# A change to a kernel

A Trainium2 kernel in raw Bass. Each change is traced through the code before it is run; then its result is given, and at the end why.

## The inputs

From the reference program:

~~~python
kernel_name = 'mk_gps_d2_gnn_r16_015d8a'
~~~

The reference program's inputs, by name, type and shape:

~~~text
x: float32 [6250, 256]
src: int32 [100000]
dst: int32 [100000]
edge_weight: float32 [100000]
L0_gnn_W1: float32 [256, 512]
L0_gnn_b1: float32 [512]
L0_gnn_W2: float32 [512, 256]
L0_gnn_b2: float32 [256]
L0_mix_Wq: float32 [256, 256]
L0_mix_Wk: float32 [256, 256]
L0_mix_Wv: float32 [256, 256]
L0_mix_Wm: float32 [256, 256]
L0_mix_W1: float32 [512, 512]
L0_mix_W2: float32 [512, 256]
L0_mix_g1: float32 [256]
L0_mix_b1: float32 [256]
L0_mix_g2: float32 [256]
L0_mix_b2: float32 [256]
L0_ffn_router_w: float32 [32, 256]
L0_ffn_router_b: float32 [32]
L0_ffn_W1: float32 [32, 256, 64]
L0_ffn_b1: float32 [32, 64]
L0_ffn_W2: float32 [32, 64, 256]
L0_ffn_b2: float32 [32, 256]
L1_gnn_weight: float32 [256, 256]
L1_mix_Wq: float32 [4, 256, 256]
L1_mix_Wk: float32 [4, 256, 256]
L1_mix_Wv: float32 [4, 256, 256]
L1_mix_Wo: float32 [4, 256, 256]
L1_mix_bo: float32 [4, 256]
L1_mix_ln1_g: float32 [4, 256]
L1_mix_ln1_b: float32 [4, 256]
L1_mix_W1: float32 [4, 256, 1024]
L1_mix_b1: float32 [4, 1024]
L1_mix_W2: float32 [4, 1024, 256]
L1_mix_b2: float32 [4, 256]
L1_mix_ln2_g: float32 [4, 256]
L1_mix_ln2_b: float32 [4, 256]
L1_ffn_router_w1: float32 [256, 128]
L1_ffn_router_b1: float32 [128]
L1_ffn_router_w2: float32 [128, 6]
L1_ffn_router_b2: float32 [6]
L1_ffn_expert_w1: float32 [6, 256, 256]
L1_ffn_expert_b1: float32 [6, 256]
L1_ffn_expert_w2: float32 [6, 256, 256]
L1_ffn_expert_b2: float32 [6, 256]
L1_ffn_expert_w3: float32 [6, 256, 256]
L1_ffn_expert_b3: float32 [6, 256]
~~~

## The kernel

This version passes the check below. Parts that the changes do not touch are left out, as marked.

~~~python
from contextlib import ExitStack
import concourse.bass as bass
from concourse import mybir
from concourse.alu_op_type import AluOpType as ALU
F32 = mybir.dt.float32
BF16 = mybir.dt.bfloat16
I32 = mybir.dt.int32
U32 = mybir.dt.uint32
ACT = mybir.ActivationFunctionType
AX = mybir.AxisListType
N, D, E = 6250, 256, 100000
T = 125
NT = N // T
CH = 2 * T
NC = N // CH
NP = (NC + 1) // 2
P = 128
EM = E // P
EC = EM + 1
LAST = E - P * EM
STRIP = 14
# ... lines 22 to 24 left out
NG = (E + NT * (GR - 1)) // GR
NS = 2 * NG
# ... lines 27 to 34 left out
ROUND = 12582912.0
GUESS = 0x5F3759DF
MASKED = 1e30
SECOND = 1024.0
PADDING = 1 << 24
HIGH = (SECOND / 2 - 0.5, 1.0 / SECOND)
# ... lines 41 to 98 left out
class Steps:
    def __init__(self, sem, names, total=NC, base=0):
        self.sem, self.count, self.made = sem, {}, base
# ... lines 102 to 135 left out
class Stages:
    def __init__(self, sem, engine):
        self.sem, self.base, self.names, self.ahead = sem, {}, {}, {}
        self.phase, self.next, self.begun = None, 0, 0
        at = 0
# ... lines 141 to 147 left out
    def done(self, phase, stage, i, s=1):
        names, early = self.names[phase], self.ahead[phase]
        if stage in early:
            if first(i):
                return self.sem, self.base[phase] + 2 * early.index(stage) + s + 1
            i = i - 1
        at = self.base[phase] + 2 * len(early) + 2 * names.index(stage) + s + 1
        return self.sem, i * (2 * len(names)) + at
    def add(self, phase, stage, slots, s=None):
# ... lines 157 to 165 left out
        if stage not in early and len(slots) == 1:
# ... lines 167 to 171 left out
        if stage not in early and len(slots) == 1 and set(names[self.next // 2:]) <= set(early):
# ... lines 173 to 176 left out
    def all(self, phase):
        return self.sem, self.base[phase]
class Transfers:
    def __init__(self, sems, phases):
        self.sems, self.phases = sems, phases
    def done(self, phase, i, s):
        before = self.phases.index(phase) * (NP - s)
        return self.sems[s], 16 * i + 16 * (before + 1)
# ... lines 185 to 217 left out
def first(i):
    return isinstance(i, int) and i == 0
def build(nc, a, out):
    ctx = ExitStack()
    with ctx:
        def sb(name, shape, dt=F32):
            return ctx.enter_context(nc.sbuf_tensor("sb_" + name, shape, dt))
# ... lines 225 to 231 left out
        xT_d, qT_d = (dram(n, [NC, 128, 2 * CH]) for n in ("xT", "qT"))
        sorted_d = [dram(f"sorted{e}", [128 * NS, 2]) for e in range(2)]
# ... lines 234 to 236 left out
        free_all = sb("FREE", [128, NT * (D + 1)])
        SUM = [x[0:T, :].rearrange("p (t n) -> p t n", n=D + 1) for x in (state_all, free_all)]
# ... lines 239 to 245 stand in the diff
        rows = sb("rows", [128, RING, D + 1])
        onehot = work["TM"][:, :, :].rearrange("p s n -> p (s n)")[:, 0:RING * T].rearrange("p (u n) -> p u n", n=T)
        srec = sb("srec", [128, NS, 2])
        row_of = sb("row_of", [128, NS])
        gblk = sb("gblk", [1, 2, NG], I32)
        order = sb("order", [1, NT], I32)
# ... lines 252 to 257 left out
        iota_b = sb("iota_b", [P, NT])
# ... lines 259 to 282 left out
        col_at, at = {}, 0
# ... lines 284 to 308 left out
        PSUMS = bank[6:8]
# ... lines 310 to 323 left out
        KSB, rowC = W1[0:T, 3584:3840], W1[0:T, 3840:4096]
        KD, CN, CNT = (HT[:, 0, 2 * n:2 * n + 2, 0:128] for n in range(3))
        select = W1[0:NEXP, 0:1024].bitcast(BF16)
        OHT = W1[0:NEXP, 1024:1024 + 2 * CH].rearrange("p (s n) -> p s n", s=2)
        OHM = W1[0:NEXP, 1536:1536 + CH].bitcast(BF16).rearrange("p (s n) -> p s n", s=2)
        bexp0 = W1[0:NEXP, 2048:2048 + D]
        flat = [HT[:, s, :, :].rearrange("p b n -> p (b n)") for s in range(2)]
        ZA = [x.rearrange("p (s t n) -> p s t n", s=2, t=2) for x in
              (VT[:, :, :, :, :].rearrange("p s t k n -> p (s t k n)"), flat[1][0:T, 0:4 * (D + 2)])]
# ... lines 333 to 337 left out
        w1_exp = [W1[:, 0:512 * NEXP1].rearrange("p (e k n) -> p e k n", e=NEXP1, k=2)] + [
            free_all[:, 512 * NEXP1 * m:512 * NEXP1 * (m + 1)].rearrange("p (e k n) -> p e k n", e=NEXP1, k=2)
            for m in range(2)]
        bexp1 = W1[0:NEXP1, 512 * NEXP1:512 * NEXP1 + D]
        w1_rh, w1_router = part(W0, 512, 2, 128), part(W0, 768, 1, NEXP1)
        spare, taken = srec[:, :, :].rearrange("p t c -> p (t c)"), [0]
        def carve(n, of=128):
            taken[0] += n
            assert taken[0] <= 2 * NS
# ... lines 347 to 365 left out
        exp_of, in_of = (carve(NX, 1).bitcast(I32) for _ in range(2))
# ... lines 367 to 376 left out
        GW, GX = (free_all[0:T, 1024 * 9 + 8 * NT * n:1024 * 9 + 8 * NT * (n + 1)].rearrange("p (t e) -> p t e", t=NT)
# ... lines 378 to 380 left out
        def xs(n, w=1):
            return free_all[:, n * EC:(n + w) * EC]
        src_i, dst_i, ew = xs(0).bitcast(I32), xs(1).bitcast(I32), xs(2)
        pos = [xs(3).bitcast(U32), free_all[:, 8192:8192 + EC].bitcast(U32)]
        rec = [xs(4, 2), free_all[:, 8192 + EC:8192 + 3 * EC]]
        assert 7 * EC <= 8192
# ... lines 387 to 392 stand in the diff
        def strip(n, w=STRIP + 1):
            at = 8 * EC + 3 * NG + 7 * NT + 128 + NT * (STRIP + 1) * n
# ... lines 395 to 452 left out
        sort_step = sem("sort_step")
# ... lines 454 to 457 left out
        def all_scattered(e):
            return [(scattered[e][h], 16 * ((EC - h + FLYING - 1) // FLYING)) for h in range(FLYING)]
# ... lines 460 to 471 left out
        def hold(engine):
            engine.nop(nofuse=True)
        def enter(engine, phase):
# ... lines 475 to 484 left out
            if phase == "A1.0":
                for steps_done in (c0_pe, c0_act, c0_dve):
                    wait(engine, steps_done.end())
                for sems in (x2_stored, xn1_stored):
                    for j in (NC - 2, NC - 1):
                        wait(engine, moved(sems, j))
        def enter_c1(engine):
# ... lines 492 to 498 left out
            engine.wait_ge(row_free, RING + 2 * NS)
# ... lines 500 to 509 left out
                                "cleared"]}
# ... lines 511 to 523 stand in the diff
        FIRST_FIELDS = FIRST_COUNTED + 4
        FIRST_GROUPED = FIRST_FIELDS + 9
        FIRST_BASED = FIRST_GROUPED + 2
# ... lines 527 to 538 stand in the diff
            if c == (FIRST_COLUMNS, 0)[e]:
                return PLACED_AT[e]
# ... lines 541 to 543 left out
        def _(sp):
# ... lines 545 to 554 left out
            for dst, source in edges:
                sp.dma_start(dst[0:LAST, EM:EC], source[P * EM:E].rearrange("(p c) -> p c", c=1))\
# ... lines 557 to 569 left out
            def load_a0(i, slots):
                for s in slots:
                    if not first(i):
                        wait(sp, dve_done.done("A0", "z", i - 1, s))
                    sp.dma_start(XC[s], tiles(a["x"])[:, bass.ds(4 * i + 2 * s, 2), :])\
                        .then_inc(x_loaded.sems[s], 16)
            def store_a0(i, slots):
                for s in slots:
                    wait(sp, dve_done.done("A0", "z", i, s))
                    sp.dma_start(tiles(xn0_d)[:, bass.ds(4 * i + 2 * s, 2), :], ZT[s])\
                        .then_inc(z_stored.sems[s], 16)
                for s in slots:
                    wait(sp, act_done.done("A0", "zT", i, s))
                    sp.dma_start(xT_d[bass.ds(2 * i + s, 1), :, :].rearrange("u p (k n) -> p (u k) n", k=2), FT[s])\
                        .then_inc(f_stored.sems[s], 16)
                for s in slots:
                    wait(sp, dve_done.done("A0", "q", i, s))
                    sp.dma_start(tiles(q0_d)[:, bass.ds(4 * i + 2 * s, 2), :], QT[s])\
# ... lines 588 to 594 left out
            def load_b0(i, slots):
                for s in slots:
                    if not first(i):
                        wait(sp, pe_done.done("B0", "qT", i - 1, s))
                    sp.dma_start(QT[s], tiles(q0_d)[:, bass.ds(4 * i + 2 * s, 2), :])\
# ... lines 600 to 628 left out
            sp.wait_ge(sort_step, PLACED_AT[0] + BLOCKS[0])
# ... lines 630 to 639 left out
            def store_c0(j, into, source, sems):
                for t, b in enumerate(blocks_of(j)):
                    sp.dma_start(tiles(into)[:, bass.ds(b, 1), :], source[j % 2][:, t:t + 1, :]).then_inc(sems[j % 2], 16)
# ... lines 643 to 645 left out
            for j in range(-1, NC + 1):
# ... lines 647 to 657 left out
                if j == NC - 1:
                    wait(sp, c0_pe.done("g", NC - 1))
                    load_l1(0)
            for n in range(LAYERS):
# ... lines 662 to 677 left out
                def load_b1(i, slots, phase=f"B1.{n}"):
# ... lines 679 to 683 left out
                    if phase == f"B1.{LAYERS - 1}":
                        for s in slots:
                            if not first(i):
                                wait(sp, dve_done.done(phase, "xa", i - 1, s))
                            sp.dma_start(XC[s], tiles(x2_d)[:, bass.ds(4 * i + 2 * s, 2), :]).then_inc(x2_read.sems[s], 16)
# ... lines 689 to 714 left out
            def load_tile(t):
                at = sp.value_load(in_of[0:1, t:t + 1], min_val=0, max_val=NEXP1 * CAP_TILES - 1)
                sp.dma_start(XB[t % XRING].rearrange("p u n -> p (u n)").rearrange("p (t n) -> p t n", t=1),
                             by_tile(zs_d)[:, bass.ds(at, 1), :]).then_inc(tile_loaded[t % XRING], 16)
# ... lines 719 to 734 left out
            sp.wait_ge(out_stored, 16 * NC)
        @block.gpsimd
        def _(pool):
# ... lines 738 to 772 left out
            def scatter(e, c):
                if columns_placed(e, c):
                    pool.wait_ge(sort_step, columns_placed(e, c))
# ... lines 776 to 782 left out
            def gather(e, table, t):
                pool.wait_ge(row_free, e * NS + t + 1)
# ... lines 785 to 816 left out
            pool.wait_ge(row_free, RING + NS)
            pool.dma_start(srec[:], sorted_d[1].rearrange("(p t) c -> p t c", p=128)).then_inc(srec_loaded[1], 16)
            wait(pool, c0_pe.end())
            nc.gpsimd.memset(free_all[0:T, :], 0.0).then_inc(sums_zeroed, 1)
# ... lines 821 to 856 left out
        def _(act):
# ... lines 858 to 912 left out
            def body_c0(j):
# ... lines 914 to 921 left out
                def turned(stage, into):
                    if 0 <= c < NC:
                        wait(act, c0_pe.done(stage, c))
                        move(into[c % 2], pfeat(PC[0])).then_inc(*c0_act.add(stage, c))
# ... lines 926 to 1019 left out
            def relu_tile(t, stage, into, source, m):
                wait(act, x_pe.done(stage, t))
# ... lines 1022 to 1024 left out
                ins.then_inc(*x_act.add(stage, t))
# ... lines 1026 to 1041 left out
        def _(dve):
            def self_wait(phase, stage, i, s=1):
                wait(dve, dve_done.done(phase, stage, i, s))
# ... lines 1045 to 1052 left out
            def norm(phase, i, slots, source, pre="", ready=None):
# ... lines 1054 to 1063 left out
                for s in slots:
                    self_wait(phase, pre + "stats", i, s)
                    for t in range(2):
                        if t == 0:
                            hold(dve)
# ... lines 1069 to 1077 left out
            def normed(s, dst, x, t):
                return nc.vector.tensor_scalar(dst[:, t, :], x[:, t, :], MV[:, s, t, 0:1], RY[:, s, t:t + 1],
                                               ALU.subtract, ALU.mult)
            def state(i, s):
                return XM[:, bass.ds(4 * i + 2 * s, 2), :]
            for x, pad in ((src_i, PADDING), (dst_i, PADDING), (ew, 0.0)):
                nc.vector.memset(x[:, EM:EC], pad).then_inc(edges_padded, 1)
# ... lines 1085 to 1093 left out
            def steps(count):
                count = [count]
                def step(ins):
                    ins.then_inc(sort_step, 1)
                    count[0] += 1
                    dve.wait_ge(sort_step, count[0])
                return step
# ... lines 1101 to 1103 left out
            def blocks_of_keys(step, key):
                step(nc.vector.tensor_copy(keyf, key))
                step(nc.vector.tensor_scalar(blk, keyf, float((T - 1) / 2), 1.0 / T, ALU.subtract, ALU.mult))
                step(nc.vector.tensor_scalar(blk, blk, ROUND, ROUND, ALU.add, ALU.subtract))
            def halves_of_blocks(step):
                step(nc.vector.tensor_scalar(half, blk, 0.5, 0.5, ALU.subtract, ALU.mult))
                step(nc.vector.tensor_scalar(half, half, ROUND, ROUND, ALU.add, ALU.subtract))
                step(nc.vector.scalar_tensor_tensor(odd, half, -2.0, blk, ALU.mult, ALU.add))
# ... lines 1112 to 1126 stand in the diff
                blocks_of_keys(step, src_i)
                nc.vector.scalar_tensor_tensor(f0, blk, float(-T), keyf, ALU.mult, ALU.add).then_inc(lanes_made, 1)
                dve.wait_ge(lanes_made, 1)
                halves_of_blocks(step)
                for k in range(NT // 2):
                    dve.wait_ge(sort_step, FIRST_READY - NT // 2 + max(k - 1, 0))
                    nc.vector.scalar_tensor_tensor((is_b, scan)[k % 2], half, iota_b[:, k:k + 1], step_of,
                                                   ALU.is_equal, ALU.mult, accum_out=packed[:, k:k + 1])\
                        .then_inc(sort_step, 1)
                dve.wait_ge(sort_step, FIRST_READY)
                step = steps(FIRST_READY)
                decode_counts(step)
                step(nc.vector.tensor_copy(scan, dst_i))
                step(nc.vector.scalar_tensor_tensor(f0, scan, 128.0, f0, ALU.mult, ALU.add))
                step(nc.vector.tensor_copy(f1, ew))
                step(nc.vector.memset(tmp, 0.0))
            def decode_counts(step):
                pairs_of = tot.rearrange("p (k u) -> p k u", u=2)
                first_of, second_of = (pairs_of[:, :, u:u + 1].rearrange("p k u -> p (k u)") for u in range(2))
                both_of = packed[:, 0:NT // 2]
# ... lines 1147 to 1159 stand in the diff
                own = strip_is[:, :, 1:STRIP + 1]
                lanes = iota_b[:].rearrange("p (b u) -> p b u", u=1).to_broadcast([P, NT, STRIP])
                for n in range(STRIPS):
                    columns = slice(STRIP * n, STRIP * (n + 1))
                    if n:
                        step(nc.vector.tensor_copy(strip_is[:, :, 0], strip_sums[:, :, STRIP]))
                    else:
                        step(nc.vector.tensor_scalar(strip_is[:, :, 0], base, -1.0, None, ALU.add))
                    step(nc.vector.tensor_tensor(own, blk[:, columns].rearrange("p (u c) -> p u c", u=1)
                                                 .to_broadcast([P, NT, STRIP]), lanes, ALU.is_equal))
                    step(nc.vector.tensor_tensor_scan(strip_sums.rearrange("p b c -> p (b c)"),
                                                      strip_keep.rearrange("p b c -> p (b c)"),
# ... lines 1172 to 1178 stand in the diff
                masks.append(strip_is.rearrange("p b c -> p (b c)")[:, 0:EC - FIRST_COLUMNS])
                counts = [x[:, columns] for x in (scan, lane)]
                done = {}
                def after(*marks):
                    dve.wait_ge(sort_step, max([FIRST_REST] + [done[x] for x in marks if x in done]))
                def mark(ins, *of):
                    ins.then_inc(sort_step, 1)
                    done[of] = FIRST_REST + len(done) + 1
                for b in range(NT + 2):
                    if b < NT:
                        after(("copy", b - 4))
                        mark(nc.vector.tensor_scalar(masks[b % 4], blk[:, columns], iota_b[:, b:b + 1], None, ALU.is_equal),
                             "is", b)
                    if 0 <= b - 1 < NT:
                        after(("is", b - 1), ("copy", b - 3))
                        mark(nc.vector.tensor_tensor_scan(counts[(b - 1) % 2], masks[(b - 1) % 4], tmp[:, columns],
                                                          strip_sums[:, b - 1, STRIP:STRIP + 1], ALU.add, ALU.add),
                             "scan", b - 1)
                    if 0 <= b - 2:
                        after(("scan", b - 2), ("copy", b - 3))
# ... lines 1199 to 1226 stand in the diff
                step(nc.vector.memset(start, 0.0))
                step(nc.vector.tensor_scalar(gr, TOT, *to_groups, ALU.mult, ALU.add))
                step(nc.vector.tensor_scalar(gr, gr, ROUND, ROUND, ALU.add, ALU.subtract))
                step(nc.vector.tensor_scalar(grT[:], TOTT, *to_groups, ALU.mult, ALU.add))
                step(nc.vector.tensor_scalar(grT[:], grT[:], ROUND, ROUND, ALU.add, ALU.subtract))
                step(nc.vector.scalar_tensor_tensor(key_row, gr, 64.0, iota_b[:], ALU.mult, ALU.add))
                step(nc.vector.scalar_tensor_tensor(keyT[:], grT[:], 64.0, iota_p[0:NT, :], ALU.mult, ALU.add))
                step(nc.vector.tensor_scalar(is_lower[0:NT, :], key_row[0:NT, :], keyT[:], None, ALU.is_gt))
                step(nc.vector.tensor_copy(gr_wide, grT[:].to_broadcast([NT, 128])))
# ... lines 1236 to 1261 stand in the diff
                step(nc.vector.tensor_tensor(endT[:], baseT[:], grT[:], ALU.add))
                step(nc.vector.tensor_tensor(endT[:], endT[:], lastT[:], ALU.add))
                step(nc.vector.tensor_scalar(begun, iota_g, baseT[:], None, ALU.is_ge))
                step(nc.vector.scalar_tensor_tensor(within, iota_g, endT[:], begun, ALU.is_ge, ALU.subtract))
                if e == 0:
                    step(nc.vector.tensor_scalar(placed_at[0:NT, :], iota_b[0:NT, :], rankT[:], None, ALU.is_equal))
                dve.wait_ge(sort_sums, 3 * e + 3)
# ... lines 1269 to 1280 stand in the diff
            sort_first_strips()
# ... lines 1282 to 1293 left out
                    normed(s, ZT[s], XC[s], 1).then_inc(*dve_done.add("A0", "z", slots, s))
# ... lines 1295 to 1301 stand in the diff
                        .then_inc(*dve_done.add("A0", "kmin", slots, s))
# ... lines 1303 to 1313 left out
                for s in slots:
# ... lines 1315 to 1317 left out
                    elif not first(i):
# ... lines 1319 to 1325 stand in the diff
                if phase == "A0":
# ... lines 1327 to 1329 left out
                    for k in range(2):
                        ins = nc.vector.scalar_tensor_tensor(CN[:, k, :], CTX[:, k, 0:128], float(N), blocks[:],
# ... lines 1332 to 1343 left out
                nc.vector.memset(RUN[:], LOWEST)
# ... lines 1345 to 1351 stand in the diff
            nc.vector.tensor_tensor(rowB[:], rowB[:], rowC, ALU.add).then_inc(degree_step, 1)
# ... lines 1353 to 1375 left out
            def body_b0(i, slots, after):
                norm("B0", i, slots, lambda s: ptok(PB[s]), ready=lambda s: wait(dve, pe_done.done("B0", "msg", i, s)))
                for s in slots:
                    normed(s, TM[s], ptok(PB[s]), 0)
# ... lines 1380 to 1386 stand in the diff
                    if not first(i):
# ... lines 1388 to 1390 left out
                for s in slots:
# ... lines 1392 to 1398 stand in the diff
                    normed(s, TM[s], ptok(PA[s]), 0)
# ... lines 1400 to 1404 left out
                for s in slots:
                    self_wait("B0", "og", i, s)
# ... lines 1407 to 1415 stand in the diff
            def one_hots(turn):
                dve.wait_ge(row_free, turn * RING + (NS + RING))
                lanes = srec[:, bass.ds(turn * RING, RING), 0:1].to_broadcast([128, RING, T])
                nc.vector.tensor_tensor(onehot, iota_t[:].rearrange("p (u n) -> p u n", u=1).to_broadcast([128, RING, T]),
                                        lanes, ALU.is_equal).then_inc(onehot_made, RING)
            def add_groups(e, turn, g0, g1):
                for g in range(g0, g1):
                    b = dve.value_load(gblk[0:1, e, bass.ds(turn * GROUPS + g, 1)], min_val=0, max_val=NT - 1)
                    dve.wait_ge(row_free, turn * RING + (e * NS + RING + 2 * g + 2))
                    dve.wait_ge(group_added, turn * GROUPS + (e * NG + 2 + g))
                    sums = SUM[e][:, bass.ds(b, 1), :]
# ... lines 1427 to 1438 left out
            def add_sums(phase, i, slots):
                for s in slots:
# ... lines 1441 to 1443 left out
                    nc.vector.tensor_tensor(KT[s], ZT[s], SUM[1][:, bass.ds(4 * i + 2 * s, 2), 0:D], ALU.add)\
                        .then_inc(*dve_done.add(phase, "h", slots, s))
            def take_records(e):
                dve.wait_ge(srec_loaded[e], 16)
                count = [4 * e]
                def step(ins):
                    ins.then_inc(srec_taken, 1)
                    count[0] += 1
                    dve.wait_ge(srec_taken, count[0])
                word = srec[:, :, 0:1].rearrange("p t u -> p (t u)")
                step(nc.vector.tensor_scalar(row_of[:], word, 62.0, 1.0 / 128, ALU.subtract, ALU.mult))
                step(nc.vector.tensor_scalar(row_of[:], row_of[:], ROUND, ROUND, ALU.add, ALU.subtract))
                step(nc.vector.scalar_tensor_tensor(word, row_of[:], -128.0, word, ALU.mult, ALU.add))
                step(nc.vector.tensor_copy(row_of[:].bitcast(U32), row_of[:]))
            def make_one_hots(g):
                for u in range(2 * g, 2 * g + 2):
                    if u < NS:
                        dve.wait_ge(row_free, u + 1)
                        nc.vector.tensor_scalar(onehot[:, u % RING, :], iota_t[:], srec[:, u, 0:1], srec[:, u, 1:2],
                                                ALU.is_equal, ALU.mult).then_inc(onehot_made, 1)
            def add_group(g):
# ... lines 1465 to 1467 left out
                sums = SUM[0][:, bass.ds(b, 1), :]
                nc.vector.tensor_tensor(sums, sums, PSUMS[g % 2][0:T, 0:D + 1].rearrange("p (u n) -> p u n", u=1),
                                        ALU.add).then_inc(group_added, 1)
            def of_block(b):
                return XM[:, bass.ds(b, 1), :].rearrange("p u n -> p (u n)")
            def norm_c0(pre, j, sources):
# ... lines 1474 to 1478 left out
                hold(dve)
# ... lines 1480 to 1490 left out
            def normed_c0(s, t, dst, x):
                return nc.vector.tensor_scalar(dst, x, MV[:, s, t, 0:1], RY[:, s, t:t + 1], ALU.subtract, ALU.mult)
            def body_c0(j):
                c, q = j + 1, j - 1
                chain, ends = 0 <= c < NC, 0 <= q < NC
# ... lines 1496 to 1501 left out
                            make_one_hots(g + LEAD)
# ... lines 1503 to 1508 stand in the diff
                    wait(dve, moved(xn0_loaded, c))
# ... lines 1510 to 1515 left out
                if ends:
                    was = blocks_of(q)
                    wait(dve, c0_pe.done("out", q))
                    if chain:
                        wait(dve, c0_pe.done("hT", c))
                    elif q >= 2:
# ... lines 1522 to 1526 left out
                    wait(dve, c0_dve.done("x2", q))
# ... lines 1528 to 1533 stand in the diff
                        wait(dve, moved(xn1_stored, q - 2))
# ... lines 1535 to 1539 left out
                    hold(dve)
                    norm_c0("p", q, [ZT[s][:, t, :] for t in range(2)])
                    for t in range(2):
# ... lines 1543 to 1549 stand in the diff
                    for t in range(2):
                        ins = nc.vector.tensor_tensor(of_block(at[t]), XC[s][:, t, :], ptok(PC[1])[:, t, :], ALU.add)
                    ins.then_inc(*c0_dve.add("x1", c))
                    wait(dve, c0_dve.done("x1", c))
# ... lines 1554 to 1566 stand in the diff
                                            PC[1][0:T, 0:2 * NEXP].rearrange("p (t e) -> p t e", t=2),
                                            rowR[:].rearrange("p (u e) -> p u e", u=1).to_broadcast([T, 2, NEXP]),
                                            ALU.add).then_inc(*c0_dve.add("logit", c))
                    wait(dve, c0_dve.done("logit", c))
                    hold(dve)
# ... lines 1572 to 1575 left out
                    hold(dve)
# ... lines 1577 to 1582 left out
                    for t in range(2):
                        ins = nc.vector.tensor_scalar(OH[:, s, t, :], iota32[:], IXF[:, s, t, 0:1], None, ALU.is_equal)
                    ins.then_inc(*c0_dve.add("one", c))
                units(7)
                if chain:
# ... lines 1588 to 1592 left out
            take_records(0)
            for g in range(LEAD):
# ... lines 1595 to 1600 stand in the diff
                    def after(stage, i=j):
                        wait(dve, a1_dve[n].done(stage, i))
# ... lines 1603 to 1607 left out
                    if slots:
# ... lines 1609 to 1620 left out
                        nc.vector.tensor_tensor(AL[:], RUN[:], NM[:], ALU.subtract)\
                            .then_inc(*a1_dve[n].add("drop", j))
                    for s in slots_of(j + 1):
                        if j >= 1:
                            wait(dve, a1_pe[n].done("ctx", j - 1))
                        for t in range(2):
                            b = 4 * (j + 1) + 2 * s + t
                            ins = nc.vector.tensor_scalar(ZA[(j + 1) % 2][:, s, t, 0:D], XM[:, b, :], MVA[:, b, 0:1],
                                                          DY[:, b:b + 1], ALU.subtract, ALU.mult)
# ... lines 1630 to 1637 left out
                    for s in slots:
# ... lines 1639 to 1641 left out
                        nc.vector.tensor_tensor(heads(QT[s]), heads(ptok(PA[s])), per_head(s), ALU.subtract)\
# ... lines 1643 to 1685 left out
                def begin_b1(i, slots, phase=f"B1.{n}"):
# ... lines 1687 to 1694 left out
                    norm(phase, i, slots, lambda s: state(i, s),
                         ready=lambda s: (self_wait(phase, "bo", i, s), hold(dve)))
# ... lines 1697 to 1777 left out
            def body_c1(j):
                def made(stage, ins, n=j):
                    ins.then_inc(*c1_dve.add(stage, n))
                    wait(dve, c1_dve.done(stage, n))
# ... lines 1782 to 1837 left out
                if j >= 0:
# ... lines 1839 to 1842 left out
                    wait(dve, c1_pe.done("rank", j))
                    made("at", nc.vector.tensor_tensor(
                        AT[:, 0:n], PSUMS[1][0:T, 0:8 * n].rearrange("p (t e) -> p t e", t=n),
                        CAPS.rearrange("p (u e) -> p u e", u=1).to_broadcast([T, n, 8]), ALU.add))
# ... lines 1847 to 1849 left out
                    made("pos", nc.vector.tensor_reduce(POSF[:, at:at + n], PROD[:, 0:n], AX.X, ALU.add))
                    made("index", nc.vector.tensor_copy(POS[:, at:at + n], POSF[:, at:at + n]))
                    made("add", nc.vector.tensor_reduce(ADD, PAIR[:, 0:n].rearrange("p t e -> p e t"), AX.X, ALU.add))
# ... lines 1853 to 1856 left out
            def step(name, ins):
                ins.then_inc(route_step, 1)
                counts[0] += 1
                assert ROUTE_STEPS[counts[0] - 1] == name
                dve.wait_ge(route_step, counts[0])
# ... lines 1862 to 1885 left out
            def place_results():
                placed_so_far = [0]
                def place(ins):
                    ins.then_inc(y_placed, 1)
                    placed_so_far[0] += 1
                    dve.wait_ge(y_placed, placed_so_far[0])
# ... lines 1892 to 1906 left out
            def take_weights(t, m):
                if t >= 2:
                    wait(dve, x_pe.done("ab"[m], t - 2))
                nc.vector.tensor_copy(WX[m][t % 2].rearrange("p k (u n) -> p u k n", u=1),
                                      w1_exp[m][:, bass.ds(of_tile[t], 1), :, :]).then_inc(*x_dve.add(f"w{m}", t))
            def place_gates():
                def wide8(x):
                    return x.rearrange("p (t u) -> p t u", u=1).to_broadcast([T, NT, 8])
                def place(n, ins):
                    ins.then_inc(gates_placed, 1)
                    dve.wait_ge(gates_placed, n)
# ... lines 1918 to 1923 left out
            for b in range(-2, NX + 1):
# ... lines 1925 to 1927 left out
                if t < NX:
# ... lines 1929 to 1932 left out
                    nc.vector.tensor_copy(BIAS[:, t % XRING], biases[:, :, bass.ds(e, 1), :])\
# ... lines 1934 to 1943 left out
            for j in range(NC):
# ... lines 1945 to 1957 left out
        def _(pe):
# ... lines 1959 to 1980 left out
            def sort_counts(e):
                pe.wait_ge(sort_step, COUNTED_AT[e])
# ... lines 1983 to 1986 left out
                pe.wait_ge(sort_step, GROUPED_AT[e])
                nc.tensor.matmul(PSUMS[1][:, 0:NT], gr_wide, is_lower[0:NT, :], start=True, stop=True)
                nc.tensor.matmul(PSUMS[1][0:NT, 64:65], is_lower[0:NT, :], grT[:], start=True, stop=True)
# ... lines 1990 to 1996 stand in the diff
                                           start=True, stop=True)
                ins.then_inc(sort_sums, 1)
            def sum_groups(e, turn, g0, g1):
                for u in range(2 * g0, 2 * g1):
                    pe.wait_ge(gathered[u], turn * 16 + (16 * (e * NS // RING + 1)))
                    pe.wait_ge(onehot_made, turn * RING + (e * NS + u + 1))
# ... lines 2003 to 2054 left out
            def add_context(dst, s):
                for k in range(2):
                    for t in range(2):
                        ins = nc.tensor.matmul(dst[:, 256 * k:256 * k + 129], KT[s][:, t, 128 * k:128 * k + 128],
                                               VT[:, s, t, k, :], start=(t == 0), stop=(t == 1))
# ... lines 2060 to 2125 left out
            def body_c0(j):
                c = j + 1
                ffn, chain = 0 <= j < NC, 0 <= c < NC
# ... lines 2129 to 2248 left out
            for n in range(LAYERS):
# ... lines 2250 to 2299 left out
                def body_b1(i, slots, after, phase=f"B1.{n}", begin_next=begin_b1):
# ... lines 2301 to 2313 left out
                    def down(p, stage):
                        for s in slots:
# ... lines 2316 to 2318 left out
                            tokens(ptok(PA[s]), HT[:, s], w1_down, 2 * p, 2 * p + 2, p == 0, p == 3)\
                                .then_inc(*pe_done.add(phase, stage, slots, s))
# ... lines 2321 to 2342 left out
            def body_c1(j):
# ... lines 2344 to 2360 left out
                if j >= 0:
                    n = 2 * len_of(j)
                    wait(pe, c1_dve.done("pair", j))
                    rank = PSUMS[1][0:T, 0:8 * n].rearrange("p (t e) -> p t e", t=n)
# ... lines 2365 to 2368 left out
                    nc.tensor.matmul(rank, ones[0:T, 0:T], ACC.rearrange("p (u e) -> p u e", u=1).to_broadcast([T, n, 8]),
                                     start=False, stop=True, skip_group_check=True).then_inc(*c1_pe.add("rank", j))
# ... lines 2371 to 2490 left out
~~~

## The check

Each version is built for the chip and then run in the instruction-level simulator with its race detector on. The run must end, and the outputs must be finite and agree with the reference within bounds. A version can fail by a data race, a semaphore race, a deadlock, NaN or inf, wrong values, a read of memory that it has not written, or a refusal by the build. The simulator fills memory that was never written with NaN and refuses most reads of bytes that still belong to an earlier tile.

## Change 1, to the kernel above

~~~diff
--- before.py
+++ after.py
@@ -239,7 +239,8 @@
         XM = SUM[0][:, :, 0:D]
         MVA = sb("MVA", [T, NT, 2])
         work = {n: sb("work_" + n, [128, 2, 512]) for n in ("XC", "ZT", "QT", "KT", "TM", "FT", "QF")}
-        VT = sb("VT", [T, 2, 2, 2, 129])
+        VT_all = sb("VT", [128, 2, 2, 2, 129])
+        VT = VT_all[0:T, :, :, :, :]
         HT = sb("HT", [128, 2, 8, CH])
         W0 = sb("W0", [128, 2048])
         W1 = sb("W1", [128, 4096])
@@ -387,6 +388,11 @@
         keyf, blk, is_b, scan, rank, start, lane, tmp = (state_all[:, n * EC:(n + 1) * EC] for n in range(8))
         half, odd, step_of = keyf, lane, start
         iota_g, begun, within = (state_all[0:NT, n:n + NG] for n in range(8 * EC, 8 * EC + 3 * NG, NG))
+        blk_kept, at_kept = W1[:, 2304:2304 + EC], W1[:, 2304 + EC:2304 + 2 * EC]
+        kept = free_all[:, 8192 + 3 * EC:8192 + 5 * EC].rearrange("p (n c) -> p n c", n=2)
+        is_kept = [kept[:, n, :] for n in range(2)]
+        counts_kept = [VT_all[:, :, :, :, :].rearrange("p s t k n -> p (s t k n)")[:, 0:EC], free_all[:, 8192:8192 + EC]]
+        base_kept = sb("base_kept", [128, NT])
         tot, gr, key_row, base, packed, is_lower, placed_at = (
             state_all[:, n:n + NT] for n in range(8 * EC + 3 * NG, 8 * EC + 3 * NG + 7 * NT, NT))
         gr_wide = state_all[0:NT, 8 * EC + 3 * NG + 7 * NT:8 * EC + 3 * NG + 7 * NT + 128]
@@ -511,13 +517,6 @@
         def context(phase, step):
             before = sum(len(CONTEXT_STEPS[kind(p)]) for p in CONTEXTS[:CONTEXTS.index(phase)])
             return context_step, before + CONTEXT_STEPS[kind(phase)].index(step) + 1
-        PREPARED = 13
-        RANKED = PREPARED + 2 * NT
-        COUNTED = RANKED + 3
-        DECODED = COUNTED + 6
-        GROUPED = DECODED + 9
-        BASED = GROUPED + 2
-        PLACE = 2 * NT + 6
         BLOCKS = (10, 8)
         FIRST_READY = 7 + NT // 2
         FIRST_COUNTED = FIRST_READY + 3
@@ -527,12 +526,18 @@
         STRIP_STEPS = 5 + 5
         FIRST_REST = FIRST_BASED + STRIP_STEPS * STRIPS
         FIRST_PLACED = FIRST_REST + 3 * NT + 5
-        SORT_BASE = (0, FIRST_PLACED + BLOCKS[0])
-        COUNTED_AT = (FIRST_COUNTED, SORT_BASE[1] + COUNTED)
-        DECODED_AT = (FIRST_FIELDS, SORT_BASE[1] + DECODED)
-        GROUPED_AT = (FIRST_GROUPED, SORT_BASE[1] + GROUPED)
-        PLACED_AT = (FIRST_PLACED, SORT_BASE[1] + BASED + PLACE)
-        SORT_END = PLACED_AT[1] + BLOCKS[1]
+        SECOND_BEGUN = FIRST_PLACED + BLOCKS[0]
+        SECOND_READY = SECOND_BEGUN + 11
+        SECOND_COUNTED = SECOND_READY + NT // 2 + 3
+        SECOND_GROUPED = SECOND_COUNTED + 9
+        SECOND_BASED = SECOND_GROUPED + 3
+        SECOND_KEPT = SECOND_BASED + BLOCKS[1] + 2
+        SECOND_PLACED = SECOND_KEPT + 3 * NT + 6
+        COUNTED_AT = (FIRST_COUNTED, SECOND_COUNTED)
+        DECODED_AT = (FIRST_FIELDS, SECOND_COUNTED)
+        GROUPED_AT = (FIRST_GROUPED, SECOND_GROUPED)
+        BLOCKS_AT = (FIRST_PLACED, SECOND_BASED)
+        PLACED_AT = (FIRST_PLACED, SECOND_PLACED)
         def columns_placed(e, c):
             if e == 0 and c < FIRST_COLUMNS and c % STRIP == 0:
                 return FIRST_BASED + STRIP_STEPS * (c // STRIP + 1)
@@ -1112,15 +1117,46 @@
                 step(nc.vector.tensor_scalar(step_of, odd, SECOND - 1.0, 1.0, ALU.mult, ALU.add))
             def sort_prepare_second():
                 f0, f1 = fields_of(1)
-                step = steps(SORT_BASE[1])
+                step = steps(SECOND_BEGUN)
                 blocks_of_keys(step, dst_i)
                 step(nc.vector.scalar_tensor_tensor(f0, blk, float(-T), keyf, ALU.mult, ALU.add))
                 halves_of_blocks(step)
                 step(nc.vector.tensor_copy(scan, src_i))
                 step(nc.vector.scalar_tensor_tensor(f0, scan, 128.0, f0, ALU.mult, ALU.add))
                 step(nc.vector.memset(f1, 1.0))
-                step(nc.vector.memset(rank, 0.0))
-                step(nc.vector.memset(tmp, 0.0))
+            def sort_second_count(k):
+                dve.wait_ge(sort_step, k + SECOND_READY)
+                nc.vector.scalar_tensor_tensor(is_b, half, iota_b[:, bass.ds(k, 1)], step_of, ALU.is_equal, ALU.mult,
+                                               accum_out=packed[:, bass.ds(k, 1)]).then_inc(sort_step, 1)
+            def sort_second_counted():
+                dve.wait_ge(sort_step, SECOND_COUNTED - 3)
+                decode_counts(steps(SECOND_COUNTED - 3))
+            def sort_second_keep():
+                dve.wait_ge(sort_step, SECOND_KEPT - 2)
+                nc.vector.tensor_copy(blk_kept, blk).then_inc(sort_step, 1)
+                nc.vector.memset(at_kept, 0.0).then_inc(sort_step, 1)
+            def sort_second_place(c, n):
+                j, stage = n % 2, n // 2
+                b = 2 * c + j
+                before = SECOND_KEPT + 6 * c + n
+                dve.wait_ge(sort_step, before - (0 if n == 5 else 1 if c or n else 0))
+                if stage == 0:
+                    ins = nc.vector.tensor_scalar(is_kept[j], blk_kept, iota_b[:, b:b + 1], None, ALU.is_equal)
+                elif stage == 1:
+                    ins = nc.vector.tensor_tensor_scan(counts_kept[j], is_kept[j], is_kept[j], base_kept[:, b:b + 1],
+                                                       ALU.add, ALU.max)
+                else:
+                    ins = nc.vector.copy_predicated(at_kept, is_kept[j].bitcast(I32), counts_kept[j])
+                ins.then_inc(sort_step, 1)
+            def sort_second_slots():
+                dve.wait_ge(sort_step, SECOND_PLACED - 6)
+                step, at, slot = steps(SECOND_PLACED - 6), at_kept, is_kept[0]
+                step(nc.vector.tensor_scalar(at, at, -1.0, None, ALU.add))
+                step(nc.vector.tensor_scalar(slot, at, 63.5, 1.0 / 128, ALU.subtract, ALU.mult))
+                step(nc.vector.tensor_scalar(slot, slot, ROUND, ROUND, ALU.add, ALU.subtract))
+                step(nc.vector.scalar_tensor_tensor(at, slot, -128.0, at, ALU.mult, ALU.add))
+                step(nc.vector.scalar_tensor_tensor(at, at, float(NS), slot, ALU.mult, ALU.add))
+                step(nc.vector.tensor_copy(pos[1], at))
             def sort_first_counts():
                 f0, f1 = fields_of(0)
                 step = steps(0)
@@ -1147,13 +1183,13 @@
                 step(nc.vector.tensor_scalar(second_of, both_of, *HIGH, ALU.subtract, ALU.mult))
                 step(nc.vector.tensor_scalar(second_of, second_of, ROUND, ROUND, ALU.add, ALU.subtract))
                 step(nc.vector.scalar_tensor_tensor(first_of, second_of, -SECOND, both_of, ALU.mult, ALU.add))
-            def slots_placed(step, e, columns):
+            def slots_placed(step, columns):
                 at, slot = (x[:, columns] for x in (start, lane))
                 step(nc.vector.tensor_scalar(slot, at, 63.5, 1.0 / 128, ALU.subtract, ALU.mult))
                 step(nc.vector.tensor_scalar(slot, slot, ROUND, ROUND, ALU.add, ALU.subtract))
                 step(nc.vector.scalar_tensor_tensor(at, slot, -128.0, at, ALU.mult, ALU.add))
                 step(nc.vector.scalar_tensor_tensor(at, at, float(NS), slot, ALU.mult, ALU.add))
-                step(nc.vector.tensor_copy(pos[e][:, columns], at))
+                step(nc.vector.tensor_copy(pos[0][:, columns], at))
             def sort_first_strips():
                 dve.wait_ge(strip_kept, 2)
                 step = steps(FIRST_BASED)
@@ -1172,7 +1208,7 @@
                                                       strip_is.rearrange("p b c -> p (b c)"), 0.0, ALU.mult, ALU.add))
                     step(nc.vector.tensor_tensor(strip_own, own, strip_sums[:, :, 1:STRIP + 1], ALU.mult))
                     step(nc.vector.tensor_reduce(start[:, columns], strip_own.rearrange("p b c -> p c b"), AX.X, ALU.add))
-                    slots_placed(step, 0, columns)
+                    slots_placed(step, columns)
             def sort_first_rest():
                 columns = slice(FIRST_COLUMNS, EC)
                 masks = [x[:, columns] for x in (is_b, rank, keyf)]
@@ -1199,28 +1235,7 @@
                         mark(nc.vector.copy_predicated(start[:, columns], masks[(b - 2) % 4].bitcast(I32),
                                                        counts[(b - 2) % 2]), "copy", b - 2)
                 dve.wait_ge(sort_step, FIRST_PLACED - 5)
-                slots_placed(steps(FIRST_PLACED - 5), 0, columns)
-            def sort_rank(e, k):
-                before = SORT_BASE[e] + PREPARED
-                dve.wait_ge(sort_step, k * 4 + before)
-                nc.vector.scalar_tensor_tensor(is_b, half, iota_b[:, bass.ds(k, 1)], step_of, ALU.is_equal, ALU.mult)\
-                    .then_inc(sort_step, 1)
-                dve.wait_ge(sort_step, k * 4 + (before + 1))
-                nc.vector.tensor_tensor_scan(scan, is_b, tmp, 0.0, ALU.add, ALU.add).then_inc(sort_step, 1)
-                dve.wait_ge(sort_step, k * 4 + (before + 2))
-                nc.vector.tensor_copy(packed[:, bass.ds(k, 1)], scan[:, EC - 1:EC]).then_inc(sort_step, 1)
-                hold(dve)
-                nc.vector.copy_predicated(rank, is_b.bitcast(I32), scan).then_inc(sort_step, 1)
-            def sort_decode(e):
-                dve.wait_ge(sort_step, SORT_BASE[e] + RANKED)
-                step = steps(SORT_BASE[e] + RANKED)
-                decode_counts(step)
-                step(nc.vector.tensor_scalar(is_b, rank, *HIGH, ALU.subtract, ALU.mult))
-                step(nc.vector.tensor_scalar(is_b, is_b, ROUND, ROUND, ALU.add, ALU.subtract))
-                step(nc.vector.scalar_tensor_tensor(rank, is_b, -SECOND, rank, ALU.mult, ALU.add))
-                step(nc.vector.tensor_tensor(is_b, is_b, rank, ALU.subtract))
-                step(nc.vector.tensor_tensor(is_b, is_b, odd, ALU.mult))
-                step(nc.vector.tensor_tensor(rank, rank, is_b, ALU.add))
+                slots_placed(steps(FIRST_PLACED - 5), columns)
             def sort_groups(e):
                 dve.wait_ge(sort_sums, 3 * e + 1)
                 step = steps(DECODED_AT[e])
@@ -1236,26 +1251,10 @@
                 dve.wait_ge(sort_sums, 3 * e + 2)
                 step(nc.vector.tensor_copy(base, BASE))
                 step(nc.vector.scalar_tensor_tensor(base, base, float(GR), BEFORE, ALU.mult, ALU.add))
-            is_b2 = lane
-            def sort_start(k):
-                before = SORT_BASE[1] + BASED
-                for j, buffer in enumerate((is_b, is_b2)):
-                    dve.wait_ge(sort_step, k * 4 + (before + j - 1))
-                    nc.vector.tensor_scalar(buffer, blk, iota_b[:, bass.ds(2 * k + j, 1)],
-                                            base[:, bass.ds(2 * k + j, 1)], ALU.is_equal, ALU.mult)\
-                        .then_inc(sort_step, 1)
-                for j, buffer in enumerate((is_b, is_b2)):
-                    dve.wait_ge(sort_step, k * 4 + (before + 2 * j + 1))
-                    nc.vector.tensor_tensor(start, start, buffer, ALU.add)\
-                        .then_inc(sort_step, 1)
-            def sort_place_second():
-                begun = SORT_BASE[1] + BASED + 2 * NT
-                dve.wait_ge(sort_step, begun)
-                step = steps(begun)
-                step(nc.vector.scalar_tensor_tensor(start, start, -1.0, rank, ALU.add, ALU.add))
-                slots_placed(step, 1, slice(0, EC))
+                if e == 1:
+                    step(nc.vector.tensor_copy(base_kept[:], base))
             def sort_blocks(e):
-                step = steps(PLACED_AT[e])
+                step = steps(BLOCKS_AT[e])
                 step(nc.vector.tensor_copy(baseT[:], BASET))
                 step(nc.vector.tensor_copy(rankT[:], RANKT))
                 step(nc.vector.tensor_scalar(lastT[:], rankT[:], float(NT - 1), float(NG), ALU.is_equal, ALU.mult))
@@ -1269,12 +1268,9 @@
                 step(nc.vector.tensor_scalar(gblk[:, e, :], TILE_OF, -1.0, None, ALU.mult))
                 if e == 0:
                     step(nc.vector.tensor_copy(order[:], ORDER))
-            def rank_beside(i, h):
+            def count_beside(i, h):
                 if not (isinstance(i, int) and 4 * i + 2 * h >= NT):
-                    sort_rank(1, i * 2 + h)
-            def start_beside(i, h):
-                if not (isinstance(i, int) and 4 * i + 2 * h >= NT):
-                    sort_start(i * 2 + h)
+                    sort_second_count(i * 2 + h)
             dve.wait_ge(consts_made, 8)
             sort_first_counts()
             sort_groups(0)
@@ -1295,7 +1291,7 @@
             def body_a0(i, slots, after):
                 if after:
                     begin_a0(i + 1, after)
-                rank_beside(i, 0)
+                count_beside(i, 0)
                 for s in slots:
                     wait(dve, pe_done.done("A0", "k", i, s))
                     nc.vector.tensor_scalar(KT[s], ptok(PB[s]), 0.0, None, ALU.min)\
@@ -1319,7 +1315,7 @@
                         self_wait("A0", "ctx", i - 1, 1)
                     nc.vector.tensor_tensor(CTX[:], CTX[:], PB[s][:, :].rearrange("p (k n) -> p k n", k=2)[:, :, 0:129],
                                             ALU.add).then_inc(*dve_done.add("A0", "ctx", slots, s))
-                rank_beside(i, 1)
+                count_beside(i, 1)
             pairs_next(dve, begin_a0, body_a0)
             self_wait("A0", "ctx", NP - 1)
             def make_context(phase):
@@ -1345,7 +1341,7 @@
                 nc.vector.memset(CTX[:], 0.0).then_inc(context_step, 1)
                 wait(dve, context(phase, "cleared"))
             make_context("A0")
-            sort_decode(1)
+            sort_second_counted()
             sort_groups(1)
             enter(dve, "B0")
             dve.wait_ge(weights_loaded["B0"], weight_loads["B0"])
@@ -1380,7 +1376,6 @@
                     normed(s, TM[s], ptok(PB[s]), 1).then_inc(*dve_done.add("B0", "m", slots, s))
                 if after:
                     begin_b0(i + 1, after)
-                start_beside(i, 0)
                 for s in slots:
                     wait(dve, z_loaded.done("B0", i, s))
                     wait(dve, x_loaded.done("B0", i, s))
@@ -1392,7 +1387,6 @@
                     self_wait("B0", "ox", i, s)
                     nc.vector.tensor_tensor(KT[s], KT[s], both(rowB[:]), ALU.add)\
                         .then_inc(*dve_done.add("B0", "or", slots, s))
-                start_beside(i, 1)
                 norm("B0", i, slots, lambda s: ptok(PA[s]), "o",
                      ready=lambda s: wait(dve, pe_done.done("B0", "out", i, s)))
                 for s in slots:
@@ -1407,9 +1401,9 @@
                     nc.vector.tensor_tensor(KT[s], KT[s], TM[s], ALU.add)\
                         .then_inc(*dve_done.add("B0", "r", slots, s))
             pairs_next(dve, begin_b0, body_b0)
-            sort_place_second()
             sort_blocks(1)
-            dve.wait_ge(sort_step, SORT_END)
+            sort_second_keep()
+            dve.wait_ge(sort_step, SECOND_KEPT)
             nc.vector.memset(zero[:], 0.0)
             nc.vector.memset(state_all[0:T, :], 0.0).then_inc(agg_zeroed, 1)
             dve.wait_ge(agg_zeroed, 1)
@@ -1503,6 +1497,9 @@
                 def blocks_of(step):
                     return [dve.value_load(order[0:1, 2 * step + t:2 * step + t + 1], min_val=0, max_val=NT - 1)
                             for t in range(2)]
+                def place(n):
+                    if chain:
+                        sort_second_place(c, n)
                 if chain:
                     at = blocks_of(c)
                     dve.wait_ge(group_added, 2 + min(NG, UNITS * (c + 1)))
@@ -1528,6 +1525,7 @@
                     hold(dve)
                     norm_c0("n", q, [KT[s][:, t, :] for t in range(2)])
                 units(1)
+                place(0)
                 if ends:
                     scale_c0("n", q)
                     if not chain and q >= 2:
@@ -1543,7 +1541,9 @@
                         ins = nc.vector.tensor_copy(MVA[:, bass.ds(was[t], 1), :], MV[:, s, t:t + 1, :])
                     ins.then_inc(*c0_dve.add("ptake", q))
                 units(2)
+                place(1)
                 units(3)
+                place(2)
                 if chain:
                     wait(dve, c0_pe.done("g", c))
                     wait(dve, moved(r_loaded, c))
@@ -1554,13 +1554,16 @@
                     hold(dve)
                     norm_c0("", c, [of_block(b) for b in at])
                 units(4)
+                place(3)
                 if chain:
                     scale_c0("", c)
                     for t in range(2):
                         ins = normed_c0(s, t, QT[s][:, t, :], of_block(at[t]))
                     ins.then_inc(*c0_dve.add("z", c))
                 units(5)
+                place(4)
                 units(6)
+                place(5)
                 if chain:
                     wait(dve, c0_pe.done("logit", c))
                     nc.vector.tensor_tensor(LG[:, s, :, :],
@@ -1595,6 +1598,8 @@
                 make_one_hots(g)
             for j in range(-2, NC + 1):
                 body_c0(j)
+                if j == NC - 2:
+                    sort_second_slots()
             enter(dve, "A1.0")
             for n in range(LAYERS):
                 def body_a1(j, n=n):
@@ -1990,7 +1995,7 @@
                 nc.tensor.matmul(PSUMS[1][0:NT, 65:66], is_lower[0:NT, :], ones[0:NT, 0:1], start=True, stop=True)\
                     .then_inc(sort_sums, 1)
             def sort_tiles(e):
-                pe.wait_ge(sort_step, PLACED_AT[e] + 8 - e)
+                pe.wait_ge(sort_step, BLOCKS_AT[e] + 8 - e)
                 ins = nc.tensor.matmul(PSUMS[1][0:1, 0:NG], iota_p[0:NT, :], within, start=True, stop=True)
                 if e == 0:
                     ins = nc.tensor.matmul(PSUMS[1][0:1, NG:NG + NT], iota_p[0:NT, :], placed_at[0:NT, :],
~~~

### Trace

1. The hunks in order.
 - Buffers: `VT` becomes partitions 0:T of a 128-partition `VT_all`.
 - New views: `blk_kept` and `at_kept` in W1; `is_kept` and `counts_kept[1]` in free_all; `counts_kept[0]` in VT. `base_kept` [128, NT] is a new tensor.
 - `sort_step` constants for the second sort are replaced.
 - The prepare step loses two memsets. New count, keep, place and slots functions appear.
 - `slots_placed` loses `e`. `sort_rank`, `sort_decode`, `sort_start` and `sort_place_second` go.
 - `sort_groups(1)` gains a copy to `base_kept`.
 - A0 calls `count_beside`. B0 loses `start_beside`. After B0 come `sort_blocks(1)` and `sort_second_keep()`.
 - C0 calls `place(0..5)`, then `sort_second_slots()` after j = NC-2. PE waits on `BLOCKS_AT`.

2. Sizes: NT = 50, NC = 25, NP = 13, EM = 781, EC = 782.
 - Prepare: `blocks_of_keys` 3, f0 1, halves 4 (with `step_of`), copy 1, f0 1, memset 1, which is 11. `SECOND_READY = SECOND_BEGUN + 11` agrees.
 - Counts: k = 2i+h for i = 0..12. At i = 12, h = 1 the guard 4*12+2 >= 50 skips, so k = 0..24 gives 25. `decode_counts` adds 3, which matches `NT // 2 + 3`.
 - Groups: memset, gr twice, grT twice, key_row, keyT, is_lower and gr_wide make 9. Base copy, base scale and base_kept make 3.
 - Blocks(1): baseT, rankT, lastT, endT twice, begun, within, gblk make 8. PE waits for `BLOCKS_AT[1] + 7`, which is `within`.
 - Keep 2, place 25*6 = 150 = 3*NT, slots 6. Every constant agrees.

3. Does the counting form lose a dependency? Trip k waits for `k + SECOND_READY`, so every earlier count has completed: k = 0 waits for READY, k = 12 for READY+12, k = 24 for READY+24. Reuse of `is_b` is therefore ordered. The mask times `step_of` is accumulated into `packed[:, k]`, as in the first sort. The largest packed sum is 782*1024 = 800768, below 2^24, so it is exact. The ranks formerly written beside the counts are no longer read, since `sort_place_second` is gone. The dynamic `accum_out` column is the new operand form; no printed operand restriction forbids it, though the build treatment is not visible.

4. Does `sort_groups(1)` destroy something needed? It does `memset(start, 0.0)`, and `start` is `step_of`. All 25 counts precede it through the wait for `SECOND_COUNTED - 3` and the stepped decode. `blk` is a separate slice of state_all and survives. `base_kept` is copied after `base` through `step`, so the later state_all memset cannot remove it.

5. Do the PE waits match the moved blocks? `sort_counts(1)` waits for SECOND_COUNTED, reached after decode. `GROUPED_AT[1]` is reached after gr_wide. `sort_tiles(1)` waits for BLOCKS_AT[1]+7, while DVE waits for `sort_sums` 6 before gblk; `within` is complete at +7. No cycle there. BASET and RANKT were also read after B0 before the change, with the PSUM writes at the same program position, so B0 gains no new PSUM lifetime.

6. Is `blk` erased before it is saved? `sort_second_keep` waits for SECOND_KEPT-2, copies `blk` and clears `at_kept`. Then `dve.wait_ge(sort_step, SECOND_KEPT)` precedes `memset(state_all[0:T, :], 0.0)`. PE's read of `within` finished before gblk. The copy is safe.

7. Overlaps. blk_kept is W1 columns 2304:3086 and at_kept is 3086:3868. bexp0 ends at 2304, OHM and select lie below it. KSB is 3584:3840 and rowC starts at 3840, so at_kept crosses both. rowC is consumed into rowB before B0, and at_kept is cleared after B0. The use of KSB past context making is not printed. is_kept occupies free_all 10538:12102 of 12850, after rec[1] at 8974:10538. counts_kept[1] is 8192:8974, the same bytes as pos[1], which is written last. counts_kept[0] needs 782 of VT's 1032 elements, and all 128 partitions now exist.

8. Place waits. `before = SECOND_KEPT + 6*c + n`, and normally the instruction waits for before-1.
 - c = 0: n0 waits KEPT and writes is0. n1 waits KEPT and writes is1. n2 waits KEPT+1, so is0 is complete. n3 waits KEPT+2, so is1 is complete. n4 waits KEPT+3, so scan0 is complete. n5 waits KEPT+5, so scan1 and the earlier at_kept copy are complete.
 - c = 12: n0 waits KEPT+71, covering the old copy0, so is0 may be rewritten. n1 waits KEPT+72, covering old copy1. n2 and n3 then reuse counts safely.
 - c = 24: b = 48 and 49, and the last value is KEPT+150.
 The Trainium skill's VectorE page warns that the DRAIN after every DVE op does not make a same-engine read-after-write safe; each dependent pair here has a semaphore wait. VectorE is strict FIFO, so these thresholds cannot be met by a later instruction overtaking.

9. Scan values. The scan computes (mask + state) max mask from `base_kept`. With base nonnegative, state+mask is never below mask, so it yields base plus running count. For base 7 and mask 1,0,1 it yields 8,8,9; subtracting 1 gives 7 and 8 at the two matches. The old form was start - 1 + rank, the same. Unmatched padding stays 0 and becomes -1, also the old value. The mask is 1.0 or 0.0 bitcast to I32, nonzero exactly where wanted. The operands start at partition 0, so no quadrant mismatch arises.

10. Slots. After j = 23, c = 24 has been placed. The wait is SECOND_PLACED-6 = KEPT+150. Six stepped instructions follow: minus one, slot twice, at twice, pos. `slot` reuses is_kept[0] after its last copy. pos[1] is written over counts_kept[1] after copy1 completed.

11. Can Pool deadlock? `columns_placed(1, 0)` gives PLACED_AT[1], now reached near the end of C0. DVE in C0 waits for group_added, which needs `gather(0, ...)`. If Pool issued scatter(1, 0) ahead of a needed gather, a cycle would form. Pool's loops are left out, so the order is open; the printed tail only shows sorted_d[1] loaded after row_free reaches RING+NS. Nothing printed places the scatter earlier.

12. Can SP overwrite W1 early? At j == NC-1, SP waits for c0_pe "g" of NC-1 and calls `load_l1(0)`. at_kept is still live during place(4), place(5) and slots, all after that "g". A write of load_l1 into W1 2304:3868 would race unless a left-out wait of SP orders it; its destinations are left out. select, OHT, OHM and bexp0 also occupy W1 in C0 until its last feed-forward step, which is later than "g". That bounds a whole-W1 load but not one of the upper columns.

13. VT's lifetime: add_context reads it in A0, finished before B0. ZA[0] uses it from A1; `enter(dve, "A1.0")` follows the last place. Where the ones in ZA[0] columns D:D+1 are written is left out. ZA[1] shares HT, which C0 uses, so its constants need writing after C0. free_all is cleared by Pool after c0_pe.end, and Pool's scatter itself waits for PLACED_AT[1].

14. Weighing: counts, values and reuse distances close. The riskiest new access is at_kept late in C0; its DVE ordering closes by the n = 5 wait and the wait for SECOND_PLACED-6, while the W1 load and Pool order stay unseen. No printed line leads to a failure, so a pass is forecast, with a deadlock or a W1 race as the residual risks.

Verdict before the run: it passes the check (chance of passing: 72 in 100).

### Result

The version passed the check. It also gave the right result on a Trainium2 chip.

## Why change 1 passed

A near version read memory that it had not written, or went out of bounds:

~~~text
RuntimeError: Attempt to read data for sbuf tensor sb_W1 (id: 19) accessed memory that's partially uninitialized
~~~

From that version to this one:

~~~diff
--- before.py
+++ after.py
@@ -532,6 +532,6 @@
         SECOND_GROUPED = SECOND_COUNTED + 9
         SECOND_BASED = SECOND_GROUPED + 3
-        SECOND_KEPT = SECOND_BASED + BLOCKS[1] + 1
-        SECOND_PLACED = SECOND_KEPT + 3 * NT + 5
+        SECOND_KEPT = SECOND_BASED + BLOCKS[1] + 2
+        SECOND_PLACED = SECOND_KEPT + 3 * NT + 6
         COUNTED_AT = (FIRST_COUNTED, SECOND_COUNTED)
         DECODED_AT = (FIRST_FIELDS, SECOND_COUNTED)
@@ -1133,6 +1133,7 @@
                 decode_counts(steps(SECOND_COUNTED - 3))
             def sort_second_keep():
-                dve.wait_ge(sort_step, SECOND_KEPT - 1)
+                dve.wait_ge(sort_step, SECOND_KEPT - 2)
                 nc.vector.tensor_copy(blk_kept, blk).then_inc(sort_step, 1)
+                nc.vector.memset(at_kept, 0.0).then_inc(sort_step, 1)
             def sort_second_place(c, n):
                 j, stage = n % 2, n // 2
@@ -1149,6 +1150,7 @@
                 ins.then_inc(sort_step, 1)
             def sort_second_slots():
-                dve.wait_ge(sort_step, SECOND_PLACED - 5)
-                step, at, slot = steps(SECOND_PLACED - 5), at_kept, is_kept[0]
+                dve.wait_ge(sort_step, SECOND_PLACED - 6)
+                step, at, slot = steps(SECOND_PLACED - 6), at_kept, is_kept[0]
+                step(nc.vector.tensor_scalar(at, at, -1.0, None, ALU.add))
                 step(nc.vector.tensor_scalar(slot, at, 63.5, 1.0 / 128, ALU.subtract, ALU.mult))
                 step(nc.vector.tensor_scalar(slot, slot, ROUND, ROUND, ALU.add, ALU.subtract))
@@ -1251,5 +1253,5 @@
                 step(nc.vector.scalar_tensor_tensor(base, base, float(GR), BEFORE, ALU.mult, ALU.add))
                 if e == 1:
-                    step(nc.vector.tensor_scalar(base_kept[:], base, -1.0, None, ALU.add))
+                    step(nc.vector.tensor_copy(base_kept[:], base))
             def sort_blocks(e):
                 step = steps(BLOCKS_AT[e])
~~~

The weakest place is `at_kept`, whose only later writer in the placing is `copy_predicated(at_kept, is_kept[j].bitcast(I32), counts_kept[j])`. It writes only where a mask holds. With LAST = 100000 - 128*781 = 32, column 781 is padding on partitions 32 to 127: 96 elements whose block matches none of 0 to 49. What keeps it right is `nc.vector.memset(at_kept, 0.0)`, counted in `SECOND_KEPT` and waited for before the first place.

The near version lacks that memset, and its message names `sb_W1` as "partially uninitialized". The reader is likely the first slot `tensor_scalar`, or the predicated copy if the simulator reads its destination; the message names neither. The rule, that unwritten bytes may as a rule not be read, comes from the check and the message.

The moved -1 belongs with it. Zero padding plus the final `-1.0` gives -1, the removed formula's `start - 1 + rank` with both zero. The unshifted base also stays nonnegative: with base 0 shifted to -1, the scan's `ALU.max` would turn a first match into 1 instead of 0. The constants follow: keep 2 steps, slots 6, `SECOND_PLACED` = `SECOND_KEPT` + 156.

The trace in hindsight. The forecast was right. Steps 6 and 9 decided it: the clear precedes the placing, "Unmatched padding stays 0 and becomes -1", and the base is nonnegative. Step 9 did not ask what unmatched elements hold without the clear, which is the near version's fault. Steps 11, 12 and 13 rested on left-out lines: Pool's issue order, the destinations of `load_l1`, and where ZA's constants are written; step 7 left KSB's later use open. Step 12's account of how long the other W1 views live is a guess too. The passing runs showed no deadlock, and the simulator's detector found no race; the separate chip run gave the right result. The dynamic `accum_out` of step 3 was accepted as well.

To carry over. When a fully written result is replaced by predicated copies into a reused buffer, check which elements no mask selects, who initialises them before the first read, and that the initial value and any moved offset still give those elements their old result.
